# A change to a kernel

A Trainium2 kernel in raw Bass. Each change is traced through the code before it is run; then its result is given, and at the end why.

## The inputs

From the reference program:

~~~python
kernel_name = 'mk_vit_tower_d1_tok_img1024_r4_1ed54f'
~~~

The reference program's inputs, by name, type and shape:

~~~text
x: float32 [64, 3, 224, 224]
L0_tok_W: float32 [768, 256]
L0_attn_in_w: float32 [256, 256]
L0_attn_in_b: float32 [256]
L0_attn_mod_w1: float32 [256, 1024]
L0_attn_mod_b1: float32 [1024]
L0_attn_mod_w2: float32 [1024, 256]
L0_attn_mod_b2: float32 [256]
L0_attn_kernel: float32 [256, 64]
L0_attn_out_w: float32 [256, 256]
L0_attn_out_b: float32 [256]
L0_ffn_base_W: float32 [256, 256]
L0_ffn_base_b: float32 [256]
L0_ffn_shared_A: float32 [16, 256]
L0_ffn_shared_B: float32 [256, 16]
L0_ffn_routed_A: float32 [6, 16, 256]
L0_ffn_routed_B: float32 [6, 256, 16]
L0_ffn_router_W: float32 [6, 256]
L0_ffn_router_b: float32 [6]
~~~

## The kernel

This version passes the check below. Parts that the changes do not touch are left out, as marked.

~~~python
from collections import namedtuple
from contextlib import ExitStack
import numpy as np
import concourse.bass as bass
from concourse import mybir
F32 = mybir.dt.float32
F32R = mybir.dt.float32r
I32 = mybir.dt.int32
U16 = mybir.dt.uint16
ACT = mybir.ActivationFunctionType
ALU = mybir.AluOpType
AX_X = mybir.AxisListType.X
P = 128
# ... lines 14 to 16 left out
FLAT = CHANNELS * PATCH * PATCH
DIM = 256
HID = 1024
# ... lines 20 to 26 left out
PAIR = 2
GROUPS = IMAGES // PAIR
GT = PAIR * N_TOK
KT = FLAT // P
DH = DIM // P
HC = HID // P
# ... lines 33 to 35 left out
BANK = 512
TILE = 128
TILES = 3
N_TILES = IMAGES * N_TOK // TILE
ROUNDS = GROUPS + 1
# ... lines 41 to 45 left out
ALONE = 2
ROW = 3 * TILE + DIM
CONSTS = (DIM, DH, DH, HC, TILES * EXPERTS, TILES * EXPERTS * EXPERTS)
RSQRT_MAGIC, RSQRT_K1, RSQRT_K2 = 1595932665.0, 0.703952253, 2.38924456
# ... lines 50 to 56 stand in the diff
GateRoom = namedtuple("GateRoom", "n wide small cmp thr bias gated")
TURN_AT = 5
def intake_tiles(r):
    return {0: (0, 1, 2, 3), 2: (4, 5, 6, 7)}[r] if r < 3 else (3 * r - 1, 3 * r, 3 * r + 1)
def output_tiles(d):
    return tuple(range(3 * d, min(3 * d + 3, N_TILES)))
# ... lines 63 to 69 left out
def in_range(g):
    return 0 <= g < GROUPS
def tower_program(nc: bass.Bass, first, x_first, x_second, x_third, x_fourth, x_rest, tok_w, in_w, w1, w2, taps_d, out_w,
                  base_wt, shared_d, route_w, routed_bt, consts_d, quad_consts_d, ident_d, dft_d, inverse_d, out):
    ctx = ExitStack()
    with ctx:
        def sb(name, shape, dt=F32):
            return ctx.enter_context(nc.sbuf_tensor(name, shape, dt))
        def sem(name):
            return ctx.enter_context(nc.semaphore(name))
        def pair(name, shape):
            return sb(name + "_h", shape, F32R), sb(name + "_l", shape, F32R)
        tokw_h, tokw_l = pair("tokw", [P, KT, DIM])
        inw_h, inw_l = pair("inw", [P, DH, DIM])
        w1_h, w1_l = pair("w1", [P, DH, HID])
        w2_h, w2_l = pair("w2", [P, HC, DIM])
# ... lines 86 to 91 left out
        ident = sb("ident", [P, P])
# ... lines 93 to 95 left out
        patches = sb("patches", [P, KT, TILES * TILE])
        patches_h, patches_l = pair("patches", [P, KT, TILES * TILE])
        h_sb = sb("h_sb", [P, H_SLOTS, DIM])
        norm1 = sb("norm1", [P, TILES, DIM])
        norm2 = sb("norm2", [P, TILES, DIM])
        x1_h, x1_l = pair("x1", [P, DH, X1_RING])
        x2_h, x2_l = pair("x2", [P, DH, TILES * TILE])
        x_proj = sb("x_proj", [P, DH, GT])
        gelu = sb("gelu", [P, HC, GT])
        gelu_h, gelu_l = pair("gelu", [P, HC, GT])
# ... lines 106 to 108 left out
        prod = sb("prod", [P, 2, PAIR * DIM])
        spec_y = sb("spec_y", [P, 2, PAIR * DIM])
        y_h, y_l = pair("y", [P, DH, Y_RING])
        gated_h, gated_l = pair("gated", [ROUTED + 1, TILES * TILE])
        bn = sb("bn", [P, 2, TILES, 6])
        mean_var = sb("mean_var", [P, 2, TILES, 2])
        ln_tmp = sb("ln_tmp", [P, 15, 2, TILES])
        gate_small = sb("gate_small", [P, 8, TILES])
        gate_wide = sb("gate_wide", [P, 12, TILES, EXPERTS])
        y = modulated
        gated = norm1[:, :, 0:ROUTED]
        gate_cmp = norm2[:, :, :].rearrange("p t d -> p (t d)")[:, 0:2 * TILES * EXPERTS * EXPERTS]\
            .rearrange("p (c t e f) -> p c t e f", c=2, t=TILES, e=EXPERTS)
        half_rows = spec_y[:, :, :].bitcast(U16)
        halves = half_rows.rearrange("p m (b n t) -> p m b n t", b=2, t=P)
        turned_halves = prod[:, :, :].bitcast(U16).rearrange("p x n -> p (x n)")
        turned_rows = turned_halves.rearrange("p (n m c) -> p n m c", m=DH, c=P)
        turned_halves = turned_halves.rearrange("p (b x n) -> p b x n", b=2, x=2)
# ... lines 127 to 132 stand in the diff
        flat_patches = patches[:, :, :].rearrange("p k t -> p (k t)")
        wide_end = 12 * QUAD * EXPERTS
        small_end = wide_end + 8 * QUAD
        cmp_end = small_end + 2 * QUAD * EXPERTS * EXPERTS
# ... lines 137 to 156 left out
        def quad_norm(t):
            return norm2[:, t, :] if t < TILES else x_proj[:, 0, 0:DIM]
        def channels(spectrum, x, m):
            return spectrum[0:NF, x, :].rearrange("p (i c) -> p i c", i=PAIR)[:, :, m * P:(m + 1) * P]
        y_sin = prod[:, :, :].rearrange("p a n -> p (a n)")[:, 0:DH * PAIR * NF]\
# ... lines 162 to 164 left out
        rows_ps = ctx.enter_context(nc.psum_tensor("rows_ps", [P, 3, BANK], F32))
        rows_flat = rows_ps[:, :, :].rearrange("p b n -> p (b n)")
        def bank(i, use):
            return rotating[:, (USES * i + use) % 3]
# ... lines 169 to 185 left out
        weight_in = {n: sem(n + "_in") for n in ("in_w", "w1", "w2", "dft", "route", "out_w", "routedb", "base")}
# ... lines 187 to 220 left out
        fold_turned = sem("fold_turned")
        act_gate_exp = sem("act_gate_exp")
        dve_whole = sem("dve_whole")
# ... lines 224 to 230 stand in the diff
        act_patches_hi = sem("act_patches_hi")
        act_norm1 = sem("act_norm1")
        act_quad_norm = sem("act_quad_norm")
# ... lines 234 to 253 left out
        act_gelu = sem("act_gelu")
        act_gelu_hi = sem("act_gelu_hi")
# ... lines 256 to 258 left out
        act_x2_hi = sem("act_x2_hi")
# ... lines 260 to 264 left out
        dve_norm2 = sem("dve_norm2")
# ... lines 266 to 270 left out
        dve_y = sem("dve_y")
# ... lines 272 to 280 left out
        gelu_lo_early = sem("gelu_lo_early")
# ... lines 282 to 295 left out
        first_f = [first_wait[k][:, 0:3 * TILE] if k < ALONE else patches[:, k, :] for k in range(KT)]
# ... lines 297 to 299 left out
        second_wait = h_sb[:, H_SLOTS - KT:H_SLOTS, :]
# ... lines 301 to 317 left out
        splits = {
# ... lines 319 to 325 left out
            "dft": [(None, dft_wait, dft_h[:, :, 0:NF], dft_l[:, :, 0:NF])],
# ... lines 327 to 336 left out
        def _(sp):
            def weight(n):
                for src, waiting, hi, lo in splits[n]:
                    sp.dma_start(waiting, src).then_inc(weight_in[n], 16)
            def load_patches(r):
                if r == 2:
                    sp.wait_ge(dve_first_lo, KT)
                    sp.dma_start(patches[:, :, 0:2 * TILE], x_fourth).then_inc(patches_in, 16)
                else:
                    sp.wait_ge(pool_patches_lo, KT * (r - 2))
                    sp.dma_start(patches[:, :, :], x_rest[r - 3]).then_inc(patches_in, 16)
# ... lines 348 to 356 stand in the diff
                slot = tiles[0] % H_SLOTS
                sp.dma_start(out_v[:, tiles[0]:tiles[-1] + 1, :], h_sb[:, slot:slot + len(tiles), :])\
                    .then_inc(result_out, 16)
            for n, (a, b) in enumerate(CHUNKS):
                if a < ALONE:
                    sp.dma_start(first_wait[a], first[:, a, :]).then_inc(first_in[n], 16)
                else:
                    sp.dma_start(tokw_wait[n], tok_w[:, a:b, :]).then_inc(tok_w_in[n], 16)
                    sp.dma_start(patches[:, a:b, :], x_first[:, a - ALONE:b - ALONE, :]).then_inc(first_in[n], 16)
            sp.dma_start(second_wait, x_second).then_inc(second_in, 16)
            weight("in_w")
            sp.dma_start(third, x_third).then_inc(third_in, 16)
            sp.dma_start(taps_in, taps_d).then_inc(setup_in, 16)
            sp.dma_start(ident[:, :], ident_d).then_inc(ident_in, 16)
            weight("w1")
            sp.dma_start(consts[:, :], consts_d).then_inc(consts_in, 16)
            load_patches(2)
            weight("w2")
            sp.dma_start(inverse[:, :, :], inverse_d).then_inc(inverse_in, 16)
            sp.dma_start(dft_wait, dft_d).then_inc(weight_in["dft"], 16)
            sp.wait_ge(tok_w_lo, len(CHUNKS))
            sp.wait_ge(pe_embed, 4)
            for n in ("route", "out_w", "routedb", "base"):
                weight(n)
            sp.dma_start(shared_in_sb, shared_d).then_inc(shared_in, 16)
            for i in range(1, GROUPS):
                if i >= 2:
                    transpose_fold(i - 2)
                if i + 2 < ROUNDS:
                    load_patches(i + 2)
                else:
                    sp.wait_ge(pool_patches_lo, KT * (ROUNDS - 2))
# ... lines 389 to 394 stand in the diff
                slot = tiles[0] % H_SLOTS
                sp.dma_start(out_v[:, tiles[0]:tiles[-1] + 1, :], h_sb[:, slot:slot + len(tiles), :])\
                    .then_inc(result_out, 16)
            sp.wait_ge(result_out, 16 * (GROUPS - 2 + 3))
        @block.gpsimd
        def _(pool):
            def split_lo(n):
                pool.wait_ge(weight_hi, ORDER.index(n) + 1)
                for src, waiting, hi, lo in splits[n]:
                    ins = pool.tensor_tensor(lo, waiting, hi.bitcast(F32), ALU.subtract)
                ins.then_inc(weight_lo, 1)
            def split_w1():
                pool.wait_ge(weight_hi, ORDER.index("w1") + 1)
                for src, waiting, hi, lo in splits["w1"]:
                    pool.tensor_tensor(lo, waiting, hi.bitcast(F32), ALU.subtract).then_inc(w1_lo, 1)
            def patches_lo(r, ks):
                n = 2 * TILE if r == 2 else TILES * TILE
                for k in ks:
                    pool.wait_ge(act_patches_hi, KT * r + k + 1)
                    pool.tensor_tensor(patches_l[:, k, 0:n], patches[:, k, 0:n], patches_h[:, k, 0:n].bitcast(F32),
                                       ALU.subtract).then_inc(pool_patches_lo, 1)
            def gelu_lo(g, j):
                pool.wait_ge(act_gelu_hi, 4 * g + j + 1)
                pool.tensor_tensor(gelu_l[:, 2 * j:2 * j + 2, :], gelu[:, 2 * j:2 * j + 2, :],
                                   gelu_h[:, 2 * j:2 * j + 2, :].bitcast(F32), ALU.subtract)\
                    .then_inc(gelu_lo_early, 1)
            def fold(g, m):
# ... lines 422 to 433 left out
                pool.tensor_tensor(folded[:, m, 1, :, 1:NF], fwd, back, ALU.subtract).then_inc(pool_fold, 1)
            def half_spectrum():
                pool.wait_ge(quad_ones_row, 1)
                pool.wait_ge(dve_half_spec, 1)
                for x, op in ((0, ALU.subtract), (1, ALU.add)):
                    pool.tensor_tensor(channels(spec_y, x, 0), channels(spec_y, x, 0), channels(prod, x, 0), op)\
# ... lines 440 to 453 left out
            patches_lo(2, range(KT))
            pool.wait_ge(w1_lo, len(splits["w1"]))
            pool.memset(folded[:, :, :, :, :], 0.0).then_inc(pad_zero, 1)
            for i in range(1, GROUPS):
                mid, tail = i - 1, i - 3
                if i == 1:
                    for n in LATER:
                        split_lo(n)
                else:
                    if in_range(tail):
# ... lines 464 to 475 stand in the diff
            gelu_lo(last, 0)
            gelu_lo(last, 1)
            fold(last, 0)
# ... lines 479 to 483 left out
        def _(act):
            def split_hi(n):
# ... lines 486 to 488 left out
                for src, waiting, hi, lo in splits[n]:
                    ins = act.activation(hi, waiting, ACT.Copy)
                ins.then_inc(weight_hi, 1)
            def split_w2_hi(pieces):
                act.wait_ge(weight_in["w2"], 16 * len(splits["w2"]))
                for n in pieces:
                    src, waiting, hi, lo = splits["w2"][n]
                    act.activation(hi, waiting, ACT.Copy).then_inc(w2_hi, 1)
            def patches_hi(r, ks=range(KT)):
                act.wait_ge(patches_in, 16 * (r - 1))
                act.wait_ge(pe_embed, 2 if r == 2 else 2 * r)
                n = 2 * TILE if r == 2 else TILES * TILE
                for k in ks:
                    act.activation(patches_h[:, k, 0:n], patches[:, k, 0:n], ACT.Copy).then_inc(act_patches_hi, 1)
# ... lines 503 to 507 left out
            def normalise(r):
                act.wait_ge(dve_ln, LN_STEPS * r)
                for t in range(2 if r == 2 else TILES):
                    ps, which, at = next_rows[t] if r == 2 else rows_flat[:, t * DIM:(t + 1) * DIM], 0, t
# ... lines 512 to 514 left out
            def first_x1_hi():
                for m in range(DH):
                    act.wait_ge(pe_turn_x1, m + 1)
                    act.activation(x1_h[:, m, 0:BANK], turn[:, m, :], ACT.Copy).then_inc(act_x1_hi, 1)
            def x1_hi(r):
                tiles = intake_tiles(r)
                act.wait_ge(pe_turn_x1, r + 1)
                for off, at, n in ring_spans(tiles[0] * TILE, len(tiles) * TILE, X1_RING):
                    ins = act.activation(x1_h[:, :, at:at + n], turn[:, :, off:off + n], ACT.Copy)
                ins.then_inc(act_x1_hi, 1)
            def project(g, ms):
                for m in ms:
                    act.wait_ge(pe_in, DH * g + m + 1)
                    if m == 0:
                        if g > 0:
                            act.wait_ge(dve_mod, DH * g)
                        else:
                            act.wait_ge(consts_in, 16)
                    act.activation(x_proj[:, m, :], bank(g + 1, IN[m])[:, 0:GT], ACT.Identity,
                                   bias=in_bias[:, m:m + 1]).then_inc(act_in, 1)
            def gelu_tile(g, k):
                act.wait_ge(pe_w1, HC * g + k + 1)
                if g == 0 and k == 3:
                    act.wait_ge(w2_lo, len(splits["w2"]))
                if g > 0 and k in (0, 2):
                    act.wait_ge(gelu_lo_early, 2 * (g - 1) + k // 2 + 1)
                elif g > 0 and k in (4, 6):
                    act.wait_ge(gelu_lo_late, 2 * (g - 1) + k // 2 - 1)
                act.activation(gelu[:, k, :], bank(g + 1, UP[k])[:, 0:GT], ACT.Gelu,
                               bias=b1_bias[:, k:k + 1]).then_inc(act_gelu, 1)
            def gelu_hi(g, j):
                act.wait_ge(act_gelu, HC * g + 2 * j + 2)
                act.activation(gelu_h[:, 2 * j:2 * j + 2, :], gelu[:, 2 * j:2 * j + 2, :], ACT.Copy)\
                    .then_inc(act_gelu_hi, 1)
            def fold_halves(g, m):
# ... lines 550 to 555 stand in the diff
                act.activation(gate_small[:, 7, :], gate_small[:, 1, :], ACT.Exp)
            def gate_exp(e):
                act.wait_ge(dve_gate, GATE_STEPS * e + 3)
                act.activation(gate_wide[:, 1].rearrange("p t e -> p (t e)"),
                               gate_wide[:, 0].rearrange("p t e -> p (t e)"), ACT.Exp).then_inc(act_gate_exp, 1)
            def fold_hi(g):
# ... lines 562 to 567 left out
                act.activation(fold_h[:, :, :], rows, ACT.Copy).then_inc(act_fold_hi, 1)
            def y_sine_half(m):
                act.activation(last_y_sin[:, m], last_inverted[m][:, :, 1, 0:NF], ACT.Copy).then_inc(act_y_sin, 1)
            def y_sine(g):
                for m in range(DH):
                    act.wait_ge(pe_idft, DH * g + m + 1)
                    act.activation(y_sin[:, m], inverted[:, m, :, 1, 0:NF], ACT.Copy).then_inc(act_y_sin, 1)
            def y_hi(g):
                for m in range(DH):
                    act.wait_ge(dve_y, DH * g + m + 1)
                    for off, at, n in ring_spans(g * GT, GT, Y_RING):
# ... lines 579 to 589 stand in the diff
                    act.activation(fold_h[:, x, :], turn[0:NF, x, :], ACT.Copy).then_inc(act_fold_hi, 1)
            def last_y_hi():
                off, at, n = next(ring_spans((GROUPS - 1) * GT, GT, Y_RING))
                for m in range(DH):
                    act.wait_ge(dve_y, DH * (GROUPS - 1) + m + 1)
                    act.activation(y_h[:, m, at:at + n], y[:, m].rearrange("p i t -> p (i t)")[:, off:off + n],
                                   ACT.Copy).then_inc(act_y_hi, 1)
# ... lines 597 to 603 left out
            def first_quad_tokens_out():
                for m in range(DH):
                    act.wait_ge(pe_quad_turn, m + 1)
                    act.activation(quad_x2[0][:, m, :], quad_turn[0][:, m, :], ACT.Copy).then_inc(act_quad_x2, 1)
            def last_quad_tokens_out():
                act.wait_ge(pe_quad_turn, DH + 2)
                act.activation(quad_x2[1][:, :, 2 * TILE:], last_turn[1], ACT.Copy).then_inc(act_quad_x2, 1)
# ... lines 611 to 615 left out
            def first_quad_gated_out():
                act.wait_ge(pe_quad_turned, 1)
                act.activation(quad_gated[0][0:ROUTED, :], rotating[0:ROUTED, 2, :], ACT.Copy)\
                    .then_inc(act_quad_gated, 1)
            def last_quad_gated_out():
                act.wait_ge(pe_quad_turned, 2)
                act.activation(quad_gated[1][0:ROUTED, 0:2 * TILE], quad_turned[1][0], ACT.Copy)\
                    .then_inc(act_quad_gated, 1)
            def gated_hi(d, ps):
                n = len(output_tiles(d)) * TILE
                act.wait_ge(pe_turn_gated, d + 1)
                act.activation(gated_h[0:ROUTED, 0:n], ps[0:ROUTED, 0:n], ACT.Copy).then_inc(act_gated_hi, 1)
            act.wait_ge(table_zero, 1)
            act.activation(gate_small[:, 1, :], gate_small[:, 0, :], ACT.Gelu)
            for n, (a, b) in enumerate(CHUNKS):
                act.wait_ge(first_in[n] if a < ALONE else tok_w_in[n], 16)
                act.activation(tokw_h[:, a:b, :], tokw_wait[n], ACT.Copy).then_inc(tok_w_hi, 1)
                if a >= ALONE:
                    act.wait_ge(first_in[n], 16)
                for k in range(a, b):
                    act.activation(patches_h[:, k, :], first_f[k], ACT.Copy).then_inc(act_patches_hi, 1)
            act.wait_ge(second_in, 16)
            for k in range(KT):
                act.activation(second_h[:, k, :], second_wait[:, k, :], ACT.Copy).then_inc(act_patches_hi, 1)
# ... lines 640 to 644 left out
            for img in range(PAIR):
                ins = act.activation(spec_k[:, :, img * DIM:(img + 1) * DIM],
                                     rotating[0:NF, 1, :].rearrange("p (c n) -> p c n", c=2), ACT.Copy)
            ins.then_inc(spectrum_ready, 1)
            patches_hi(2, range(KT // 2))
            for i in range(1, GROUPS):
                mid, back, tail = i - 1, i - 2, i - 3
# ... lines 652 to 681 stand in the diff
                if i == 1:
                    for n in LATER:
                        split_hi(n)
                if in_range(back):
                    y_sine(back)
                    y_hi(back)
                if i + 2 < ROUNDS:
# ... lines 689 to 703 stand in the diff
            gated_hi(last - 2, bank(GROUPS, TURN_GATED))
            gelu_tile(last, 4)
            gelu_hi(last, 1)
            gelu_tile(last, 5)
            gelu_hi(last, 2)
            gelu_tile(last, 6)
            gelu_tile(last, 7)
            gelu_hi(last, 3)
# ... lines 712 to 728 left out
        def _(dve):
            def first_rounds_lo():
                for n, (a, b) in enumerate(CHUNKS):
                    dve.wait_ge(tok_w_hi, n + 1)
                    dve.tensor_tensor(tokw_l[:, a:b, :], tokw_wait[n], tokw_h[:, a:b, :].bitcast(F32),
                                      ALU.subtract).then_inc(tok_w_lo, 1)
                    for k in range(a, b):
                        dve.wait_ge(act_patches_hi, k + 1)
                        dve.tensor_tensor(patches_l[:, k, :], first_f[k], patches_h[:, k, :].bitcast(F32),
                                          ALU.subtract).then_inc(dve_first_lo, 1)
                for k in range(KT):
                    dve.wait_ge(act_patches_hi, KT + k + 1)
                    dve.tensor_tensor(second_l[:, k, :], second_wait[:, k, :], second_h[:, k, :].bitcast(F32),
                                      ALU.subtract).then_inc(dve_first_lo, 1)
            def split_inw():
                dve.wait_ge(weight_hi, ORDER.index("in_w") + 1)
                for src, waiting, hi, lo in splits["in_w"]:
                    dve.tensor_tensor(lo, waiting, hi.bitcast(F32), ALU.subtract).then_inc(inw_lo, 1)
            def base_sums():
                dve.wait_ge(setup_mm, 2 + DH)
                dve.wait_ge(weight_in["base"], 16)
                for k in range(DH):
                    dve.tensor_tensor(base_wait[:, k, :], rows_ps[:, 1, k * DIM:(k + 1) * DIM], base_wait[:, k, :],
                                      ALU.add).then_inc(base_sum, 1)
            def split_w2():
                for n, (src, waiting, hi, lo) in enumerate(splits["w2"]):
                    dve.wait_ge(w2_hi, n + 1)
                    dve.tensor_tensor(lo, waiting, hi.bitcast(F32), ALU.subtract).then_inc(w2_lo, 1)
# ... lines 757 to 774 left out
            def keep_next_h(n):
# ... lines 776 to 778 left out
                ps = rows_ps[:, 2 if n == 0 else 0, :].rearrange("p (t d) -> p t d", t=2)
                dve.tensor_tensor(h_sb[:, slot:slot + 2, :], ps, bias_rows(2), ALU.add).then_inc(dve_next_h, 1)
# ... lines 781 to 835 left out
            def normalise(d, norm, which):
# ... lines 837 to 839 left out
                ins.then_inc(dve_norm2, 1)
# ... lines 841 to 845 left out
            def first_x1_lo():
                for m in range(DH):
                    dve.wait_ge(act_x1_hi, m + 1)
                    dve.tensor_tensor(x1_l[:, m, 0:BANK], turn[:, m, :], x1_h[:, m, 0:BANK].bitcast(F32),
                                      ALU.subtract).then_inc(dve_x1_lo, 1)
# ... lines 851 to 859 left out
            def gate_logits(e):
# ... lines 861 to 863 left out
                dve.tensor_tensor(logits, round_routes[:, 0:TILES, ROUTED:ROUTE_COLS],
                                  router_bias.rearrange("p (t e) -> p t e", t=TILES), ALU.add).then_inc(dve_gate, 1)
# ... lines 866 to 870 left out
            def gate_ranks(e):
# ... lines 872 to 878 left out
                dve.tensor_tensor(gate_cmp[:, 0], other, own, ALU.subtract).then_inc(dve_gate, 1)
# ... lines 880 to 908 left out
            def gelu_lo(g, j):
                dve.wait_ge(act_gelu_hi, 4 * g + j + 1)
                dve.tensor_tensor(gelu_l[:, 2 * j:2 * j + 2, :], gelu[:, 2 * j:2 * j + 2, :],
                                  gelu_h[:, 2 * j:2 * j + 2, :].bitcast(F32), ALU.subtract)\
                    .then_inc(gelu_lo_early if j < 2 else gelu_lo_late, 1)
# ... lines 914 to 928 left out
            def fold_lo(g):
                dve.wait_ge(act_fold_hi, g + 1)
                rows = turn if g == GROUPS - 2 else whole
                dve.tensor_tensor(fold_l[:, :, :], rows[0:NF, :, :], fold_h[:, :, :].bitcast(F32),
                                  ALU.subtract).then_inc(dve_fold_lo, 1)
            def real_products(g):
# ... lines 935 to 937 left out
                dve.tensor_tensor(spec_y[0:NF, 0, :], turn[0:NF, 0, :], spec_k[:, 0, :], ALU.mult)
                dve.tensor_tensor(prod[0:NF, 0, :], turn[0:NF, 1, :], spec_k[:, 1, :], ALU.mult)
            def imaginary_products(g):
                dve.tensor_tensor(spec_y[0:NF, 1, :], turn[0:NF, 1, :], spec_k[:, 0, :], ALU.mult)
                dve.tensor_tensor(prod[0:NF, 1, :], turn[0:NF, 0, :], spec_k[:, 1, :], ALU.mult).then_inc(dve_spec, 1)
            def spectrum_of_y(g):
                dve.wait_ge(dve_spec, 3 * g + 1)
                dve.tensor_tensor(spec_y[0:NF, 0, :], spec_y[0:NF, 0, :], prod[0:NF, 0, :], ALU.subtract)\
                    .then_inc(dve_spec, 1)
                dve.tensor_tensor(spec_y[0:NF, 1, :], spec_y[0:NF, 1, :], prod[0:NF, 1, :], ALU.add)\
                    .then_inc(dve_spec, 1)
            def whole_y(g):
                for m in range(DH):
                    dve.wait_ge(act_y_sin, DH * g + m + 1)
                    dve.tensor_tensor(y[:, m, :, 0:NF], inverted[:, m, :, 0, 0:NF], y_sin[:, m], ALU.add)
                    dve.tensor_tensor(y[:, m, :, NF:N_TOK], inverted[:, m, :, 0, HALF - 1:0:-1],
                                      y_sin[:, m, :, HALF - 1:0:-1], ALU.subtract).then_inc(dve_y, 1)
            def y_lo(g):
                for m in range(DH):
                    dve.wait_ge(act_y_hi, DH * g + m + 1)
                    for off, at, n in ring_spans(g * GT, GT, Y_RING):
                        ins = dve.tensor_tensor(y_l[:, m, at:at + n],
                                                y[:, m].rearrange("p i t -> p (i t)")[:, off:off + n],
                                                y_h[:, m, at:at + n].bitcast(F32), ALU.subtract)
                    ins.then_inc(dve_y_lo, 1)
            def add_mixer(d, two, one):
                tiles = output_tiles(d)
                slot = tiles[0] % H_SLOTS
                dve.wait_ge(pe_out, 2 * d + 1)
                hs = h_sb[:, slot:slot + 2, :]
                dve.tensor_tensor(hs, two.rearrange("p (t d) -> p t d", t=2), hs, ALU.add).then_inc(dve_h2, 1)
# ... lines 969 to 979 stand in the diff
                dve.wait_ge(act_gated_hi, d + 1)
                dve.tensor_tensor(gated_l[0:ROUTED, 0:n], ps[0:ROUTED, 0:n], gated_h[0:ROUTED, 0:n].bitcast(F32),
                                  ALU.subtract).then_inc(dve_gated_lo, 1)
            def last_fold():
# ... lines 984 to 988 left out
                dve.tensor_tensor(folded[:, 1, 1, :, 1:NF], fwd, back, ALU.subtract).then_inc(dve_last_fold, 1)
            def last_fold_lo():
                for x in range(2):
                    dve.wait_ge(act_fold_hi, GROUPS + x)
                    dve.tensor_tensor(fold_l[:, x, :], turn[0:NF, x, :], fold_h[:, x, :].bitcast(F32),
                                      ALU.subtract).then_inc(dve_fold_lo, 1)
            def half_products(m):
                y_re, y_im, p_re, p_im = (channels(a, x, m) for a in (spec_y, prod) for x in range(2))
# ... lines 997 to 1004 left out
                if m == 1:
                    dve.wait_ge(dve_half_spec, 2)
                    dve.tensor_tensor(y_re, y_re, p_re, ALU.subtract)
                    dve.tensor_tensor(y_im, y_im, p_im, ALU.add).then_inc(dve_half_spec, 1)
            def whole_y_half(m):
# ... lines 1010 to 1012 left out
                dve.tensor_tensor(y[:, m, :, NF:N_TOK], cosine[:, :, HALF - 1:0:-1],
                                  last_y_sin[:, m, :, HALF - 1:0:-1], ALU.subtract).then_inc(dve_y, 1)
            def last_y_lo():
                off, at, n = next(ring_spans((GROUPS - 1) * GT, GT, Y_RING))
                for m in range(DH):
                    dve.wait_ge(act_y_hi, DH * (GROUPS - 1) + m + 1)
                    dve.tensor_tensor(y_l[:, m, at:at + n], y[:, m].rearrange("p i t -> p (i t)")[:, off:off + n],
                                      y_h[:, m, at:at + n].bitcast(F32), ALU.subtract).then_inc(dve_y_lo, 1)
# ... lines 1021 to 1049 left out
            def quad_logits(q):
# ... lines 1051 to 1058 left out
                quad_link(q, 3, dve.tensor_tensor(room.wide[:, 0], logits, over_experts(room.small[:, 0], n),
                                                  ALU.subtract), wait=False)
# ... lines 1061 to 1101 left out
            def finish(d, rows):
                tiles = output_tiles(d)
# ... lines 1104 to 1120 left out
            for i in range(1, GROUPS):
                mid, back, tail = i - 1, i - 2, i - 3
                if in_range(tail):
                    gate_logits(tail)
                    gate_ranks(tail)
                    gate_rows(tail)
                if in_range(back):
                    join_fold(back)
                if in_range(tail):
                    gated_lo(tail, bank(i, TURN_GATED))
                if in_range(back):
# ... lines 1132 to 1143 stand in the diff
                if i == 1:
                    base_sums()
                stats = stats1(i + 1)
                if i > 1:
                    keep_h(i + 1)
                if in_range(back):
                    add_mixer(back, rows_ps[:, 2], bank(i, OUT)[:, 0:DIM])
                    stats = stats2(back, 1)
                if in_range(back):
                    layer_norm_scales(i, stats, slice(0, 2), TILES)
                else:
                    layer_norm_scales(i, stats, slice(0, 2), 2)
# ... lines 1156 to 1161 stand in the diff
                x1_lo(i + 1)
                if i == 1:
# ... lines 1164 to 1170 stand in the diff
            gate_ranks(last - 2)
            gate_rows(last - 2)
            real_products(last - 1)
            gated_lo(last - 2, bank(GROUPS, TURN_GATED))
            imaginary_products(last - 1)
            gelu_lo(last, 2)
            spectrum_of_y(last - 1)
            gelu_lo(last, 3)
            finish(last - 2, rows_ps)
# ... lines 1180 to 1218 left out
        def _(pe):
# ... lines 1220 to 1227 left out
            def first_block(ps, high, low, t, k, clear):
                toks = slice(t * TILE, (t + 1) * TILE)
                return mm3(ps, high[:, k, toks], low[:, k, toks], tokw_h[:, k, :], tokw_l[:, k, :], clear,
                           k == KT - 1, onto_read=True)
            def first_tiles():
                for k in range(KT):
# ... lines 1234 to 1238 left out
            def second_tile(n, ps):
                for k in range(KT):
                    pe.wait_ge(dve_first_lo, KT + k + 1)
                    ins = first_block(ps, second_h, second_l, n, k, k == 0)
                return ins
            def third_tile(ks):
                for k in ks:
                    ins = pe.matmul(next_rows[1], third[:, k, :], tokw_f[k], start=False, stop=k == KT - 1,
                                    skip_group_check=True)
                return ins
            def embed(r, t):
                pe.wait_ge(pool_patches_lo, KT * (r - 1))
                for k in range(KT):
                    ins = embed_block(rows_flat[:, t * DIM:(t + 1) * DIM], patches_h, patches_l, t, k)
                if t > 0:
                    ins.then_inc(pe_embed, 2 if r == 2 else 1)
            def turn_x1(r):
# ... lines 1256 to 1258 left out
                for m in range(DH):
                    for t in range(len(intake_tiles(r))):
                        ins = pe.transpose(turn[:, m, t * TILE:(t + 1) * TILE], norm1_of(r, t)[:, m * P:(m + 1) * P],
# ... lines 1262 to 1275 stand in the diff
                        .then_inc(setup_mm, 1)
            def shared_products():
                pe.wait_ge(shared_in, 16)
                for k in range(DH):
                    pe.matmul(rows_ps[:, 1, k * DIM:(k + 1) * DIM], shared_a_sb[:, k * P:(k + 1) * P],
                              shared_bt_sb, start=True, stop=True).then_inc(setup_mm, 1)
            def project(g):
                x1 = slice((g % 2) * GT, (g % 2) * GT + GT)
                pe.wait_ge(dve_x1_lo, g + 2)
                for m in range(DH):
                    if m == 1:
                        pe.wait_ge(dve_mod, DH * g - 1)
                    for c in range(DH):
                        ins = mm3(bank(g + 1, IN[m])[:, 0:GT], inw_h[:, c, m * P:(m + 1) * P],
                                  inw_l[:, c, m * P:(m + 1) * P], x1_h[:, c, x1], x1_l[:, c, x1],
                                  c == 0, c == DH - 1)
                    ins.then_inc(pe_in, 1)
            def first_project():
                x1 = slice(0, GT)
                for c in range(DH):
                    pe.wait_ge(dve_x1_lo, c + 1)
                    for m in range(DH):
                        ins = mm3(bank(1, IN[m])[:, 0:GT], inw_h[:, c, m * P:(m + 1) * P],
# ... lines 1299 to 1302 left out
            def mlp_up(g, k):
                x1 = slice((g % 2) * GT, (g % 2) * GT + GT)
                for c in range(DH):
                    ins = mm3(bank(g + 1, UP[k])[:, 0:GT], w1_h[:, c, k * P:(k + 1) * P],
                              w1_l[:, c, k * P:(k + 1) * P], x1_h[:, c, x1], x1_l[:, c, x1], c == 0, c == DH - 1)
                ins.then_inc(pe_w1, 1)
            def mlp_down(g, m, cs):
                if g == 0 and m == 0:
                    pe.wait_ge(w2_lo, len(splits["w2"]))
                for c in cs:
                    if m == 0 and c in (0, 2):
                        pe.wait_ge(gelu_lo_early, 2 * g + c // 2 + 1)
                    elif m == 0 and c in (4, 6):
                        pe.wait_ge(gelu_lo_late, 2 * g + c // 2 - 1)
                    ins = mm3(bank(g + 1, DOWN[m])[:, 0:GT], w2_h[:, c, m * P:(m + 1) * P],
                              w2_l[:, c, m * P:(m + 1) * P], gelu_h[:, c, :], gelu_l[:, c, :],
                              c == 0, c == HC - 1)
                if cs[-1] == HC - 1:
                    ins.then_inc(pe_w2, 1)
            def base_route(d, rows, hi, lo):
                pe.wait_ge(dve_x2_lo, DH * d + DH)
                for t in range(len(output_tiles(d))):
                    toks = slice(t * TILE, (t + 1) * TILE)
                    for c in range(DH):
                        ins = mm3(rows[:, t, 0:WIDE], hi[:, c, toks], lo[:, c, toks], wide_h[:, c, :],
                                  wide_l[:, c, :], c == 0, c == DH - 1)
                ins.then_inc(pe_route, 1)
            def turn_gated(d, ps):
                pe.wait_ge(gate_done, d + 1)
                for t in range(len(output_tiles(d))):
                    ins = pe.transpose(ps[0:ROUTED, t * TILE:(t + 1) * TILE], gated[:, t, :], ident[:, :])
                ins.then_inc(pe_turn_gated, 1)
# ... lines 1335 to 1350 left out
            def last_quad_out():
# ... lines 1352 to 1357 left out
                pe.wait_ge(dve_y, DH * GROUPS - 1)
                for t in (2, 3, 1):
                    half(t, 0)
                pe.wait_ge(dve_y, DH * GROUPS)
# ... lines 1362 to 1448 left out
            def dft(g):
                pe.wait_ge(dve_fold_lo, g + 1)
                for x in range(2):
                    ins = mm3(turn[0:NF, x, :], dft_h[:, x, 0:NF], dft_l[:, x, 0:NF], fold_h[:, x, :],
                              fold_l[:, x, :], True, True)
                ins.then_inc(pe_dft, 1)
# ... lines 1455 to 1470 left out
            def mixer_out(tile, ps):
                toks = slice((tile % Y_TILES) * TILE, (tile % Y_TILES) * TILE + TILE)
                for c in range(DH):
                    ins = mm3(ps, y_h[:, c, toks], y_l[:, c, toks], outw_h[:, c, :], outw_l[:, c, :],
                              c == 0, c == DH - 1)
                return ins
            def mixer_tiles(d, two, one):
                tiles = output_tiles(d)
# ... lines 1479 to 1494 left out
            third_tile(range(2, KT)).then_inc(pe_embed, 1)
            for i in range(1, GROUPS):
                mid, back, tail = i - 1, i - 2, i - 3
# ... lines 1498 to 1502 left out
                    pe.wait_ge(spectrum_ready, 1)
                else:
                    project(mid)
# ... lines 1506 to 1538 stand in the diff
                    pe.wait_ge(dve_first_h, 4)
                    shared_products()
                if i == 2:
# ... lines 1542 to 1560 stand in the diff
                if i >= 2:
                    pe.wait_ge(dve_y, DH * back + DH)
# ... lines 1563 to 1592 stand in the diff
            inverse_dft(last - 1)
            mlp_down(last, 0, range(2, HC))
            pe.wait_ge(act_gelu, HC * last + 8)
            pe.wait_ge(dve_result, last - 1)
            pe.wait_ge(dve_y_lo, DH * last)
            first_quad_out()
            mlp_down(last, 1, range(HC))
            pe.wait_ge(dve_y, DH * last)
# ... lines 1601 to 1712 left out
~~~

## The check

Each version is built for the chip and then run in the instruction-level simulator with its race detector on. The run must end, and the outputs must be finite and agree with the reference within bounds. A version can fail by a data race, a semaphore race, a deadlock, NaN or inf, wrong values, a read of memory that it has not written, or a refusal by the build. The simulator fills memory that was never written with NaN and refuses most reads of bytes that still belong to an earlier tile.

## Change 1, to the kernel above

~~~diff
--- before.py
+++ after.py
@@ -50,7 +50,7 @@
 TINY = 1.1754944e-38
 LN_STEPS = 16
 GATE_STEPS = 12
-IN, UP, TURN_GATED, OUT, DOWN = (0, 1), (2, 3, 4, 5, 7, 8, 9, 10), 6, 11, (12, 13)
+IN, UP, TURN_GATED, OUT, DOWN = (0, 1), (2, 3, 4, 5, 6, 8, 9, 10), 7, 11, (12, 13)
 USES = 14
 QUAD = 4
 QUADS = (tuple(range(N_TILES - 2 * QUAD, N_TILES - QUAD)), tuple(range(N_TILES - QUAD, N_TILES)))
@@ -127,6 +127,16 @@
         folded_halves = folded[:, :, :, :, :].bitcast(U16).rearrange("p m x i (t b) -> p m b (x i) t", b=2)
         whole = spec_y
         whole_halves = spec_y[:, :, :].bitcast(U16).rearrange("p x (n b) -> p x b n", b=2)
+        X2_COLS = TILES * DIM
+        token_halves = spec_y[:, :, :].bitcast(U16).rearrange("p m n -> p (m n)")[:, 0:2 * X2_COLS]
+        token_parts = token_halves.rearrange("p (b m t c) -> p b m t c", b=2, m=DH, t=TILES)
+        norm_parts = norm2[:, :, :].bitcast(U16).rearrange("p t (m c b) -> p b m t c", m=DH, b=2)
+        x2_turned_halves = prod[:, :, :].bitcast(U16).rearrange("p x n -> p (x n)")[:, 0:2 * X2_COLS]
+        x2_turned_rows = x2_turned_halves.rearrange("p (n c) -> p n c", c=P)
+        x2_turned_halves = x2_turned_halves.rearrange("p (b n) -> p b n", b=2)
+        x2_whole = norm2[:, :, :].rearrange("p t d -> p (t d)")
+        x2_whole_halves = x2_whole.bitcast(U16).rearrange("p (n b) -> p b n", b=2)
+        x2_whole = x2_whole.rearrange("p (m t) -> p m t", m=DH)
         def gate_room(n, wide, small, cmp, thr, bias, gated):
             return GateRoom(n, wide[:, :, 0:n], small[:, :, 0:n], cmp[:, :, 0:n], thr[:, 0:n * EXPERTS * EXPERTS],
                             bias[:, 0:n * EXPERTS], gated[:, 0:n, :])
@@ -224,7 +234,9 @@
         pe_dft = sem("pe_dft")
         pe_idft = sem("pe_idft")
         pe_out = sem("pe_out")
-        pe_turn_x2 = sem("pe_turn_x2")
+        dve_token_halves = sem("dve_token_halves")
+        x2_turned = sem("x2_turned")
+        dve_x2_whole = sem("dve_x2_whole")
         pe_route = sem("pe_route")
         pe_turn_gated = sem("pe_turn_gated")
         pe_ffn = sem("pe_ffn")
@@ -348,9 +360,14 @@
             def transpose_fold(g):
                 for m in range(DH):
                     sp.wait_ge(act_halves, DH * g + m + 1)
-                    if g > 0 and m == 0:
-                        sp.wait_ge(dve_y, DH * g)
+                    if m == 0:
+                        if g > 0:
+                            sp.wait_ge(dve_y, DH * g)
+                            sp.wait_ge(dve_x2_whole, g)
                     sp.dma_start_transpose(turned_rows[:, :, m, :], half_rows[:, m]).then_inc(fold_turned, 16)
+            def transpose_x2(d):
+                sp.wait_ge(dve_token_halves, 2 * d + 2)
+                sp.dma_start_transpose(x2_turned_rows, token_halves).then_inc(x2_turned, 16)
             def store(d):
                 tiles = output_tiles(d)
                 sp.wait_ge(dve_result, d + 1)
@@ -389,6 +406,8 @@
                     sp.dma_start(flat_patches[:, cmp_end:bias_end], quad_consts_d).then_inc(quad_consts, 16)
                 if in_range(i - 3):
                     store(i - 3)
+                if i >= 2:
+                    transpose_x2(i - 2)
             store(GROUPS - 3)
             for n, tiles in enumerate((QUADS[0], QUADS[1][0:2], QUADS[1][2:4])):
                 sp.wait_ge(dve_quad_result, n + 2)
@@ -464,12 +483,14 @@
                         pool.wait_ge(gate_done, tail + 1)
                     gelu_lo(mid, 0)
                     gelu_lo(mid, 1)
+                if i + 2 < ROUNDS:
+                    patches_lo(i + 2, (0, 1, 2))
                 fold(mid, 0)
                 if i + 2 < ROUNDS:
-                    patches_lo(i + 2, (0, 1))
+                    patches_lo(i + 2, (3, 4))
                 fold(mid, 1)
                 if i + 2 < ROUNDS:
-                    patches_lo(i + 2, range(2, KT))
+                    patches_lo(i + 2, (5,))
             last = GROUPS - 1
             whole_weights()
             pool.wait_ge(gate_done, last - 1)
@@ -550,6 +571,7 @@
                 act.wait_ge(pool_fold, DH * g + m + 1)
                 if g > 0 and m == 0:
                     act.wait_ge(pe_idft, DH * g)
+                    act.wait_ge(x2_turned, 16 * g)
                 act.activation(halves[:, m, :, :, 0:NF], folded_halves[:, m, :, :, 0:NF],
                                ACT.Copy).then_inc(act_halves, 1)
             def gate_table():
@@ -579,11 +601,10 @@
                         ins = act.activation(y_h[:, m, at:at + n],
                                              y[:, m].rearrange("p i t -> p (i t)")[:, off:off + n], ACT.Copy)
                     ins.then_inc(act_y_hi, 1)
-            def x2_hi(d, ps, hi):
-                n = len(output_tiles(d)) * TILE
+            def x2_hi(d):
+                act.wait_ge(dve_x2_whole, d + 1)
                 for m in range(DH):
-                    act.wait_ge(pe_turn_x2, DH * d + m + 1)
-                    act.activation(hi[:, m, 0:n], ps[:, m, 0:n], ACT.Copy).then_inc(act_x2_hi, 1)
+                    act.activation(x2_h[:, m, :], x2_whole[:, m, :], ACT.Copy).then_inc(act_x2_hi, 1)
             def last_fold_hi():
                 for x in range(2):
                     act.wait_ge(pe_turn_fold, 1 + DH)
@@ -652,30 +673,32 @@
                 if in_range(back):
                     fold_halves(back, 0)
                     project(mid, (0,))
+                    if in_range(tail):
+                        x2_hi(tail)
                     fold_halves(back, 1)
                     project(mid, (1,))
                 else:
                     project(mid, range(DH))
                 if i == 1:
                     split_w2_hi(range(len(splits["w2"])))
-                if in_range(tail):
-                    gate_table()
-                    gate_exp(tail)
                 gelu_tile(mid, 0)
                 gelu_tile(mid, 1)
                 if i == 1:
                     patches_hi(2, range(KT // 2, KT))
+                if in_range(tail):
+                    gate_table()
+                    gate_exp(tail)
                 gelu_tile(mid, 2)
                 gelu_tile(mid, 3)
                 if in_range(tail):
                     gated_hi(tail, bank(i, TURN_GATED))
+                gelu_tile(mid, 4)
                 if in_range(back):
                     fold_hi(back)
+                gelu_tile(mid, 5)
                 gelu_hi(mid, 0)
-                gelu_tile(mid, 4)
-                gelu_tile(mid, 5)
+                gelu_tile(mid, 6)
                 gelu_hi(mid, 1)
-                gelu_tile(mid, 6)
                 gelu_hi(mid, 2)
                 gelu_tile(mid, 7)
                 gelu_hi(mid, 3)
@@ -689,15 +712,15 @@
                     patches_hi(i + 2)
                 normalise(i + 1)
                 x1_hi(i + 1)
-                if in_range(back):
-                    x2_hi(back, rows_ps, x2_h)
             last = GROUPS - 1
-            project(last, range(DH))
-            gate_table()
+            project(last, (0,))
+            x2_hi(last - 2)
+            project(last, (1,))
             fold_hi(last - 1)
-            gate_exp(last - 2)
             gelu_tile(last, 0)
             gelu_tile(last, 1)
+            gate_table()
+            gate_exp(last - 2)
             gelu_hi(last, 0)
             gelu_tile(last, 2)
             gelu_tile(last, 3)
@@ -969,11 +992,17 @@
                 dve.wait_ge(pe_out, 2 * d + 2)
                 hs = h_sb[:, slot + 2, :]
                 dve.tensor_tensor(hs, one, hs, ALU.add).then_inc(dve_h2, 1)
-            def x2_lo(d, ps, hi, lo):
-                n = len(output_tiles(d)) * TILE
+            def part_tokens(d):
+                dve.wait_ge(dve_norm2, d + 1)
+                for b in range(2):
+                    dve.tensor_copy(token_parts[:, b], norm_parts[:, b]).then_inc(dve_token_halves, 1)
+            def join_x2(d):
+                dve.wait_ge(x2_turned, 16 * (d + 1))
+                dve.tensor_copy(x2_whole_halves, x2_turned_halves).then_inc(dve_x2_whole, 1)
+            def x2_lo(d):
                 for m in range(DH):
                     dve.wait_ge(act_x2_hi, DH * d + m + 1)
-                    dve.tensor_tensor(lo[:, m, 0:n], ps[:, m, 0:n], hi[:, m, 0:n].bitcast(F32), ALU.subtract)\
+                    dve.tensor_tensor(x2_l[:, m, :], x2_whole[:, m, :], x2_h[:, m, :].bitcast(F32), ALU.subtract)\
                         .then_inc(dve_x2_lo, 1)
             def gated_lo(d, ps):
                 n = len(output_tiles(d)) * TILE
@@ -1132,12 +1161,13 @@
                     fold_lo(back)
                 if in_range(tail):
                     finish(tail, rows_ps)
+                for j in range(0 if i == 1 else 2, 3):
+                    gelu_lo(mid, j)
                 if in_range(back):
                     real_products(back)
                     imaginary_products(back)
                     spectrum_of_y(back)
-                for j in range(0 if i == 1 else 2, 4):
-                    gelu_lo(mid, j)
+                gelu_lo(mid, 3)
                 if in_range(back):
                     whole_y(back)
                     y_lo(back)
@@ -1156,6 +1186,8 @@
                     half_normalise(2)
                 if in_range(back):
                     normalise(back, norm2, 1)
+                if in_range(back):
+                    part_tokens(back)
                 modulate(mid, 0)
                 if i == 1:
                     keep_next_h(1)
@@ -1164,7 +1196,8 @@
                     keep_next_h(0)
                 modulate(mid, 1)
                 if in_range(back):
-                    x2_lo(back, rows_ps, x2_h, x2_l)
+                    join_x2(back)
+                    x2_lo(back)
             last = GROUPS - 1
             fold_lo(last - 1)
             gate_logits(last - 2)
@@ -1262,14 +1295,6 @@
                                            ident[:, :])
                     if r == 0 or m == DH - 1:
                         ins.then_inc(pe_turn_x1, 1)
-            def turn_x2(d, ps, norm):
-                if d < GROUPS:
-                    pe.wait_ge(dve_norm2, d + 1)
-                for m in range(DH):
-                    for t in range(len(output_tiles(d))):
-                        ins = pe.transpose(ps[:, m, t * TILE:(t + 1) * TILE], norm[:, t, m * P:(m + 1) * P],
-                                           ident[:, :])
-                    ins.then_inc(pe_turn_x2, 1)
             def spectrum_products():
                 for c in range(2):
                     pe.matmul(rotating[0:NF, 1, c * DIM:(c + 1) * DIM], tap_mats[:, c, :], taps, start=True, stop=True)\
@@ -1506,33 +1531,33 @@
                 if in_range(back):
                     if back == 0:
                         pe.wait_ge(weight_lo, len(LATER))
-                if in_range(tail):
-                    base_route(tail, rows_ps, x2_h, x2_l)
                 if in_range(mid - 1):
                     pe.wait_ge(dve_mod, DH * mid)
                 mlp_up(mid, 0)
                 pe.wait_ge(act_in, DH * mid + 1)
                 mlp_up(mid, 1)
+                if in_range(tail):
+                    base_route(tail, rows_ps, x2_h, x2_l)
                 pe.wait_ge(act_in, DH * mid + 2)
                 mlp_up(mid, 2)
                 pe.wait_ge(act_gelu, HC * mid + 1)
                 mlp_up(mid, 3)
                 pe.wait_ge(act_gelu, HC * mid + 2)
-                if in_range(tail):
-                    turn_gated(tail, bank(i, TURN_GATED))
-                pe.wait_ge(act_gelu, HC * mid + 3)
                 if i == 1:
                     pe.wait_ge(w1_lo, 3)
                 mlp_up(mid, 4)
+                pe.wait_ge(act_gelu, HC * mid + 3)
+                if in_range(tail):
+                    turn_gated(tail, bank(i, TURN_GATED))
                 pe.wait_ge(act_gelu, HC * mid + 4)
                 mlp_up(mid, 5)
+                pe.wait_ge(act_gelu, HC * mid + 5)
+                mlp_up(mid, 6)
                 if in_range(tail):
                     routed(tail, rows_ps)
+                mlp_up(mid, 7)
                 if in_range(back):
                     dft(back)
-                mlp_up(mid, 6)
-                pe.wait_ge(act_gelu, HC * mid + 5)
-                mlp_up(mid, 7)
                 if in_range(tail):
                     pe.wait_ge(dve_first_row, tail + 1)
                 if i == 1:
@@ -1542,19 +1567,19 @@
                     pe.wait_ge(base_sum, DH)
                     pe.wait_ge(dve_next_h, 2)
                 embed(i + 1, 0)
+                embed(i + 1, 1)
                 if in_range(back):
                     inverse_dft(back)
-                embed(i + 1, 1)
                 if in_range(tail):
                     pe.wait_ge(dve_result, tail + 1)
                 if i > 1:
                     embed(i + 1, 2)
-                pe.wait_ge(act_gelu, HC * mid + 6)
+                pe.wait_ge(act_gelu, HC * mid + 7)
+                mlp_down(mid, 0, (0,))
                 if in_range(back):
                     pe.wait_ge(dve_y_lo, DH * back + DH)
                     mixer_tiles(back, rows_ps[:, 2], bank(i, OUT)[:, 0:DIM])
-                pe.wait_ge(act_gelu, HC * mid + 7)
-                mlp_down(mid, 0, range(HC))
+                mlp_down(mid, 0, range(1, HC))
                 pe.wait_ge(act_gelu, HC * mid + 8)
                 turn_at = 2 if i == 1 else TURN_AT
                 mlp_down(mid, 1, range(turn_at))
@@ -1563,30 +1588,28 @@
                     pe.wait_ge(dve_h, i - 1)
                 turn_x1(i + 1)
                 mlp_down(mid, 1, range(turn_at, HC))
-                if in_range(back):
-                    turn_x2(back, rows_ps, norm2)
             last = GROUPS - 1
             project(last)
             turn_fold(last - 1)
-            base_route(last - 2, rows_ps, x2_h, x2_l)
             pe.wait_ge(dve_mod, DH * last)
             mlp_up(last, 0)
-            dft(last - 1)
             pe.wait_ge(act_in, DH * last + 1)
             mlp_up(last, 1)
+            base_route(last - 2, rows_ps, x2_h, x2_l)
             pe.wait_ge(act_in, DH * last + 2)
             mlp_up(last, 2)
+            dft(last - 1)
             pe.wait_ge(act_gelu, HC * last + 1)
             mlp_up(last, 3)
             pe.wait_ge(act_gelu, HC * last + 2)
+            mlp_up(last, 4)
+            pe.wait_ge(act_gelu, HC * last + 3)
             turn_gated(last - 2, bank(GROUPS, TURN_GATED))
-            pe.wait_ge(act_gelu, HC * last + 3)
-            mlp_up(last, 4)
             pe.wait_ge(act_gelu, HC * last + 4)
             mlp_up(last, 5)
+            pe.wait_ge(act_gelu, HC * last + 5)
+            mlp_up(last, 6)
             routed(last - 2, rows_ps)
-            mlp_up(last, 6)
-            pe.wait_ge(act_gelu, HC * last + 5)
             mlp_up(last, 7)
             pe.wait_ge(act_gelu, HC * last + 7)
             mlp_down(last, 0, (0, 1))
~~~

### Trace

1. Hunks in order.
- `UP[4]` becomes use 6 and `TURN_GATED` use 7.
- Views: `token_halves` on `spec_y`, `x2_turned_halves` on `prod`, `x2_whole` on `norm2`.
- Semaphores: `pe_turn_x2` goes; `dve_token_halves`, `x2_turned`, `dve_x2_whole` come.
- SP: `transpose_fold` gains `dve_x2_whole`; `transpose_x2` is new, last in each trip.
- Pool: `patches_lo` thirds move around `fold`.
- ACT: `fold_halves` waits on `x2_turned`; `x2_hi` reads `x2_whole` a trip later; gate and gelu steps are reordered.
- DVE: `part_tokens`, `join_x2`, new `x2_lo`; `gelu_lo(mid, 2)` moves before the products.
- PE: `turn_x2` goes; `base_route`, `turn_gated`, `dft`, `inverse_dft`, part of `mlp_down` move.

2. Sizes. DIM 256, DH 2, TILES 3: X2_COLS = 768. `spec_y` and `prod` hold 2·512 fp32, so 2048 U16; the slice takes 1536. `norm2` has 3·256 = 768 fp32, exactly `x2_whole` as 2×384. All fit, and no tensor grows.

3. Does the permutation land right? `token_parts` column is (b m t c), 12 blocks of 128. The transpose gives `x2_turned_rows[p, n, c]` with p the channel in block m, n = (b m t), c the token. Splitting as (b, 768) and copying to `(n b)` puts half b of element (m, t, token) beside its other half. `x2_whole[:, m, :]` is channel block m over 384 tokens, which is what `base_route` slices. U16 values below 2^24 survive VectorE's fp32 path. The transpose moves a 2-byte dtype into SBUF from SP (HWDGE) with 128 partitions, meeting the Trainium skill's DMA transpose limits. All transposes are on SP's stream, so the two-stream corruption hazard does not arise.

4. `spec_y` reuse, trip i, back = d. `part_tokens(d)` writes it. Earlier readers: `transpose_fold(d)`, waited through `fold_turned` before the join (body left out); ACT `fold_hi`, which `fold_lo` waits for; PE's inverse DFT, reaching DVE by `pe_idft` to `y_sine` to `act_y_sin` in `whole_y`. Next writer is ACT `fold_halves(d+1, 0)`, with `act.wait_ge(x2_turned, 16 * g)`, g = d+1: 16(d+1) is exactly transpose d complete. For g = 1 that is 16, d = 0. Group 30 does not use halves; `real_products(30)` follows `join_x2(29)` on DVE.

5. `prod` reuse. `transpose_x2(d)` writes it after `dve_token_halves` ≥ 2d+2. The last reader is `whole_y(d)`, earlier on DVE's FIFO, and `y_lo` already waited on `act_y_hi`, itself waiting for `dve_y`. Readers after: `join_x2(d)` waits the full 16(d+1). Next writer `transpose_fold(d+1)` waits `dve_x2_whole` ≥ d+1. ACT `y_sine(d+1)` comes after the products of d+1, later than the join on DVE. Could two transposes share counts in `x2_turned`? Transpose d+1 needs token halves that DVE produces after joining d, so only one is in flight.

6. `norm2`. `part_tokens` waits `dve_norm2` ≥ d+1, so the read after write has a semaphore. `join_x2` overwrites it after DVE's own read. ACT `x2_hi` waits `dve_x2_whole`; DVE `x2_lo` waits for both act increments. The following `gate_ranks` writes `gate_cmp` there after those waits, so ACT's reads are over. That closes both sides.

7. `x2_h`. ACT writes d after `dve_x2_whole` d+1; DVE got there after the gate of d−1 consumed `pe_route`. So `base_route(d-1)` has read it.

8. Deadlock around the delayed `x2_hi`? DVE ends trip i in `x2_lo(i-2)`, waiting for ACT's trip i+1: `fold_halves(i-1, 0)`, `project(i, (0,))`, `x2_hi(i-2)`. `project` needs `dve_mod` 2i, given by `modulate(i-1, 1)`, printed before `join_x2`. PE `project(i)` needs `dve_x1_lo` i+2 and `dve_mod` 2i−1, both earlier. `fold_halves` needs Pool's `fold(i-1, 0)`, which needs modulation and `act_patches_hi` of trip i, plus `x2_turned` 16(i−1), from SP's trip i. SP's earlier waits in that trip are `dve_result`, `dve_y`, `dve_x2_whole`, patches and halves, all earlier. After trip 31, `project(last, (0,))` then `x2_hi(29)` has the same shape. No cycle.

9. Pool's order. KT = 6, pieces (0,1,2),(3,4),(5,) cover it. `fold(mid, 0)` now waits behind `patches_hi(i+2)`, which needs `embed(i+1)` in PE's trip i; nothing in trip i needs `fold(mid)`. Its consumers are trip i+1, or `turn_fold(last - 1)` after the loop.

10. Rotating banks, use n over n−3. Up4 (6) over up1 (3): `act_gelu` +2. Gated (7) over up2 (4): +3. Up5 (8) over up3 (5): +4. Up6 (9) over up4 (6): +5. Up7 (10) over gated (7): `routed` stands between; its wait is left out, but it multiplies `gated_h` and `gated_l`, whose makers read that bank. When no tail exists, use 4 is the last there, covered. OUT (11) over up5: the +7 wait precedes. DOWN[0] (12) over up6: +7. DOWN[1] (13) over up7: +8. The last section repeats these. The mixer between `mlp_down(mid, 0, (0,))` and the rest uses other banks, so its start flag does not clear the open group.

11. `rows_ps`. `base_route(tail)` overwrites rows of the previous round. It waits `dve_x2_lo`, after DVE's `keep_h` and `add_mixer`; ACT's `normalise` precedes `x2_hi`, which `x2_lo` waits for. `embed(i+1, 1)` shares bank 0 with `embed(i+1, 0)`, already released by `dve_first_row`.

12. Within-trip cycle? PE: up0, up1, route, up2, up3, up4, gated, up5, up6, routed, up7, dft. ACT: gelu 0, 1, gate_exp, 2, 3, gated_hi, 4, fold_hi, 5, 6, 7. `gate_exp` needs route, before up2. Gelu 3 needs up3, gelu 4 needs up4; both precede `turn_gated`. `fold_hi` needs `join_fold`, which precedes `gated_lo` on DVE. `gelu_lo(mid, 2)` needs `gelu_hi(2)`, after gelu 6, whose up6 precedes `routed`. `dft` needs `fold_lo`, before `finish`. `inverse_dft` needs products after that. The last section: `fold_hi(30)` comes before gelu 0 and `turn_fold` before up0; `dft` after up2 waits only on `fold_lo(30)`. `gate_table` still precedes `gate_exp`, so its scratch use keeps its order against the gate steps after the exponential.

13. Trip 1: `w1_lo` 3 still precedes up4; DVE does `gelu_lo` 0, 1, 2 then 3; ACT's 3 needs no back work.

14. No fault stands. The riskiest access is ACT overwriting `spec_y` while the token transpose may still read it; `act.wait_ge(x2_turned, 16 * g)` closes it. Left-out bodies (`routed`, `fold`, the quad tail) leave some doubt. The forecast is a pass.

Verdict before the run: it passes the check (chance of passing: 80 in 100).

### Result

The version passed the check. It also gave the right result on a Trainium2 chip.

## Why change 1 passed

A near version failed with a data race:

~~~text
RaceCondition: Single-core race (core 0)
READ(gelu_h) without proper synchronization with prior op WRITE(gelu_h) which is Activation instruction #46, but this READ is only synchronized with Activation instructions through #45.
Prior Instruction I-1369 : ACT Activation wait:S[act_gelu]>=2 out=[dt.float32r@gelu_h_set:[[3136, 128], [1, 784]]] in=[dt.float32@gelu_set:[[3136, 128], [1, 784]], 0, 1, 0] func=ActivationFunctionType.Copy  update:S[act_gelu_hi]++1
[cut]
~~~

From that version to this one:

~~~diff
--- before.py
+++ after.py
@@ -697,8 +697,8 @@
                     fold_hi(back)
                 gelu_tile(mid, 5)
-                gelu_hi(mid, 2)
                 gelu_hi(mid, 0)
                 gelu_tile(mid, 6)
                 gelu_hi(mid, 1)
+                gelu_hi(mid, 2)
                 gelu_tile(mid, 7)
                 gelu_hi(mid, 3)
~~~

`act_gelu_hi` carries no tag for which piece was written: each `gelu_hi(g, j)` adds 1, and `gelu_lo(g, j)` waits for `act_gelu_hi` at `4 * g + j + 1`. The count therefore names piece j only if ACT issues j = 0, 1, 2, 3 in that order. The change rearranges exactly those lines, and the passing order keeps it: `gelu_hi(mid, 0)`, `gelu_tile(mid, 6)`, `gelu_hi(mid, 1)`, `gelu_hi(mid, 2)`, `gelu_tile(mid, 7)`, `gelu_hi(mid, 3)`.

The near version issued `gelu_hi(mid, 2)` first. For g = 0 its increment takes the count to 1, which meets the wait meant for piece 0. The message names as prior write an ACT copy into `gelu_h` with `wait:S[act_gelu]>=2`; `HC * g + 2 * j + 2` equals 2 only at g = 0, j = 0, so it is `gelu_hi(0, 0)`, #46. The read is ordered only through #45, likely `gelu_hi(0, 2)`. The message does not print the reader; likely it is VectorE's `gelu_lo(0, 0)`, since that engine does pieces 0 to 2 in trip 1 and waits for 1.

The rule comes from the code's counts and the message. The near order on a chip: not run.

The other new risk, ACT overwriting `spec_y` under the token transpose, is held by `act.wait_ge(x2_turned, 16 * g)`.

The trace in hindsight. The forecast was right. Steps 4, 5 and 8 decided it: 16(d+1) on `x2_turned`, d+1 on `dve_x2_whole`, and no cycle through the delayed `x2_hi`. The bank list of step 10 recounts correctly. A gap: step 12 says "`gelu_lo(mid, 2)` needs `gelu_hi(2)`" and checks only that no cycle forms, not that the rearranged `gelu_hi` calls still count up in j, which is where the near version broke. Steps 4, 7 and 10 rested partly on left-out bodies (`join_fold`, the gate's wait on `pe_route`, `routed`). The pass settles those doubts for the simulator; the right result on the chip agrees, though one such run does not prove each ordering.

To carry over. When a change reorders calls that increment one shared counting semaphore, check that they still issue in the index order that each waiter's threshold assumes, besides checking for cycles.
